# Group-normalised two-axis state-space convolution with a per-channel skip term

A Trainium2 kernel in raw Bass, and a series of changes to it. Each change is traced through the code, then its result is given.

Five engine queues run side by side and are ordered only by explicit semaphores. A setup phase builds the per-channel kernel rows: sine and exponential tables in `tab`, sums over modes in `p_mode`, a copy to `gb`, transposes into `p_rows`, and scaled fp16 halves in `v16`, which go through `v_dram` and come back as overlapping rows in `W`. The main phase steps through 128 half units in 8 turns of 16 steps, the middle turns in a hardware loop. Each step normalises and splits `x` into high and low fp16 parts, forms `first_product` in `z_ps`, splits that, forms `second_product` in `y_ps` and adds the skip term in `t_sb`. The sync queue loads `x` and `W` and stores the results against counts such as `u_done`, `s2_done` and `y_free`.

## The inputs

The reference program's inputs, by name, type and shape:

~~~text
x: float32 [2, 128, 256, 256]
L0_conv_D: float32 [1, 128]
L0_conv_A_re0: float32 [128, 64]
L0_conv_A_im0: float32 [128, 64]
L0_conv_C_re0: float32 [2, 128, 64]
L0_conv_C_im0: float32 [2, 128, 64]
L0_conv_log_dt0: float32 [128]
L0_conv_A_re1: float32 [128, 64]
L0_conv_A_im1: float32 [128, 64]
L0_conv_C_re1: float32 [2, 128, 64]
L0_conv_C_im1: float32 [2, 128, 64]
L0_conv_log_dt1: float32 [128]
~~~

## The kernel

This version passes the check below. Parts that the changes do not touch are left out, as marked.

~~~python
import math
from contextlib import ExitStack
import concourse.bass as bass
from concourse import mybir
ALU = mybir.AluOpType
ACT = mybir.ActivationFunctionType
AX = mybir.AxisListType
F32 = mybir.dt.float32
F16 = mybir.dt.float16
I32 = mybir.dt.int32
P = 128
B, C, L = 2, 128, 256
N = 64
GC = 4
G = C // GC
UNITS = G * B
PAIRS = UNITS * 2
LOW, HIGH = 32, 8
U_SCALE = 64.0
T_SCALE = float(2 ** 15)
Z_SCALE = 2.0 ** -15
Y_SCALE = 1.0 / (U_SCALE * T_SCALE * Z_SCALE * T_SCALE)
GN_EPS = 1e-5
TINY = 1e-30
MAGIC = 1.5 * 2 ** 23
TWO_PI = 2.0 * math.pi
# ... lines 27 to 31 left out
SPLIT_LEAD = 3
VAR_LEAD = 4
MEAN_LEAD = 8
STAT_LEAD = 12
BODY = 16
W_COLS = L + 2
def conv_block(nc, x, D, A_re, A_im, C_re, C_im, log_dt, out):
    x_v = x.rearrange("b (g c) (p s) w -> b g p c (s w)", c=GC, s=2)
    out_v = out.rearrange("b (g c) (p s) w -> b g p c (s w)", c=GC, s=2)
    v_dram = nc.dram_tensor("v_rows", [C, 4, 2 * L], F16, kind="Internal")
    y_dram = nc.dram_tensor("y_factor", [2, C // 2], F32, kind="Internal")
    ctx = ExitStack()
    with ctx:
        def sb(name, shape, dt=F32, where=ctx):
            return where.enter_context(nc.sbuf_tensor(name, shape, dt))
        def pb(name, shape, where=ctx):
            return where.enter_context(nc.psum_tensor(name, shape, F32))
        def sem(name):
            return ctx.enter_context(nc.semaphore(name))
        x_lo = sb("x_lo", [P, 4, GC, 2 * L])
        W = sb("W", [P, 2, GC * 4, W_COLS], F16)
# ... lines 53 to 87 left out
        sin1 = sb("sin1", [P, 2 * N], where=gen)
        sinh = sb("sinh", [P, 2 * N], where=gen)
        wk = sb("wk", [P, 3, 2 * N], where=gen)
        kw = sb("kw", [P, 12, 2 * N], where=gen)
        kc = sb("kc", [P, 6, 2, 2 * N], where=gen)
        mod_lo = sb("mod_lo", [P, LOW, 2 * P], where=gen)
        tab = sb("tab", [P, LOW + HIGH, 2 * P], where=gen)
        g_a = whole
        g_b = mod_lo[:, 16:32, :].rearrange("p (c a) h -> p c a h", c=2)
        gb = tab[:, 20:24, :].rearrange("p t h -> p (t h)").rearrange("p (h c a) -> p h c a", c=2, a=HIGH)
        H2 = C // 2
        g32 = tab[0:H2, 24:32, :].rearrange("p t h -> p (t h)").rearrange("p (r m) -> p r m", r=4)
        v16 = tab[0:H2, 32:40, :].rearrange("p t h -> p (t h)").bitcast(F16).rearrange(
            "p (r l m) -> p r l m", r=4, l=2)
        gabs = tab[0:H2, 18:20, :].rearrange("p t h -> p (t h)")
        l1 = sb("l1", [H2, 4], where=gen)
        rl1 = sb("rl1", [H2, 4], where=gen)
        yf = sb("yf", [H2, 2], where=gen)
        gen.close()
# ... lines 107 to 114 left out
        p_turn = pb("p_turn", [P, 4, 512], where=genp)
        p_mode = pb("p_mode", [P, C // 2, 2 * HIGH], where=genp)
        p_kturn = p_mode[:, :, :].rearrange("p h m -> p (h m)")
        genp.close()
# ... lines 119 to 198 left out
        TURNS = PAIRS // BODY
        def exists(it, j):
            return not isinstance(it, int) or 0 <= BODY * it + j < PAIRS
        def least(value):
            return max(value, 0) if isinstance(value, int) else value
        def x_tile(v):
            return x_lo[:, v] if v < 4 else x_hi[:, v - 4]
        def run_steps(eng, step):
            for j in range(-1, BODY):
                step(0, j)
            with eng.Fori(1, TURNS - 1) as it:
                for j in range(BODY):
                    step(it, j)
            for j in range(BODY):
                step(TURNS - 1, j)
        v_view = g32[:, :, :].rearrange("p (e x) (d a b) -> p e x d a b", e=2, d=2, a=HIGH)
        def row_parts(c):
            for a in range(2):
                dst = v_view[:, :, a, c, :, :].rearrange("p e a b -> p a e b")
                if c == 0:
                    dst = dst[:, ::-1, :, ::-1]
                yield dst, p_rows[:, c, :, 64 * a:64 * a + 64].rearrange("p a (e b) -> p a e b", e=2)
        @block.sync
        def _(sp):
            with nc.allow_non_contiguous_dma(reason="two numbers per channel"):
                for a in range(2):
                    sp.dma_start(ldt[:, a:a + 1], log_dt[a].rearrange("(h o) -> h o", o=1)).then_inc(s_ldt, 16)
            for a in range(2):
                sp.dma_start(a_in[:, 0, a, :], A_re[a]).then_inc(s_a, 16)
                sp.dma_start(a_in[:, 1, a, :], A_im[a]).then_inc(s_a, 16)
            for a in range(2):
                sp.dma_start(c_in[:, 0, :, a, :], C_re[a].rearrange("c h n -> h c n")).then_inc(s_c, 16)
                sp.dma_start(c_in[:, 1, :, a, :], C_im[a].rearrange("c h n -> h c n")).then_inc(s_c, 16)
            def load_x(v, g):
                sp.dma_start(x_tile(v), x_v[v % 2, g]).then_inc(x_loaded[v], 16)
            def w_rows(g, first, last):
                return bass.AP(v_dram, g * (GC * 4 * 2 * L) + first * (2 * L), [[2, P], [2 * L, last - first], [1, W_COLS]])
            def load_w(slot, g):
                sp.dma_start(W[:, slot, :, :], w_rows(g, 0, GC * 4)).then_inc(w_loaded[slot], 16)
            load_x(0, 0)
            sp.dma_start(d_bc[:, :], D.partition_broadcast(P)).then_inc(s_dbc, 16)
            for v in range(1, 4):
                load_x(v, v // 2)
            sp.wait_ge(s_mode, 1)
            load_x(4, 2)
            load_x(5, 2)
            v_rows = v_dram.ap().rearrange("(e h) r m -> e h (r m)", e=2)
            for e in range(2):
                sp.wait_ge(s_v16, 2 * e + 2)
                sp.dma_start(v_rows[e], v16[:, 2 * e:2 * e + 2, :, :].rearrange("h a l m -> h (a l m)")
                             ).then_inc(s_vout[e], 16)
            sp.wait_ge(s_vout[0], 16)
            sp.dma_start(W[:, 0, 0:8, :], w_rows(0, 0, 8)).then_inc(s_wfirst, 16)
            sp.wait_ge(s_yf, 1)
            with nc.allow_non_contiguous_dma(reason="one number per channel"):
                sp.dma_start(y_dram.ap().rearrange("e h -> h e"), yf[:, :]).then_inc(s_yout, 16)
            sp.dma_start(W[:, 0, 8:16, :], w_rows(0, 8, 16)).then_inc(w_loaded[0], 16)
            sp.wait_ge(s_yout, 16)
            sp.dma_start(y_bc[:, :], y_dram.ap().rearrange("e h -> (e h)").partition_broadcast(P)
                         ).then_inc(s_ybc, 16)
            load_x(6, 3)
            load_w(1, 1)
            load_x(7, 3)
            sp.wait_ge(s_vout[1], 16)
            def store(it, v):
                sp.wait_ge(y_free, it * (2 * BODY) + 4 * v + 6)
                sp.dma_start(out_v[v % 2, it * 4 + v // 2], t_sb[:, v % 4, :, :]).then_inc(stored[v % 4], 16)
            def unit(it, v, first, last):
                if not last:
                    sp.wait_ge(u_done, it * BODY + 2 * v + 2)
                    sp.wait_ge(t_done, it * BODY + 2 * v + 2)
                    load_x(v, it * 4 + 4 + v // 2)
                if v or not first:
                    store(it, v - 1)
                if v % 2 == 0 and not (first and v == 0) and not (last and v == 6):
                    sp.wait_ge(s2_done, it * (2 * BODY) + 4 * v)
                    load_w((v // 2 + 1) % 2, it * 4 + v // 2 + 1)
            for v in range(8):
# ... lines 277 to 282 left out
            for c in (0, 2):
                sp.wait_ge(y_free, 2 * PAIRS + c)
                sp.dma_start(out_v[1, G - 1, :, c:c + 2], t_sb[:, 3, c:c + 2, :]).then_inc(stored[3], 16)
            for v in range(4):
                sp.wait_ge(stored[v], 32 * TURNS + (16 if v == 3 else 0))
        @block.gpsimd
        def _(pool):
            pool.memset(ident[:, :], 0.0).then_inc(s_const, 1)
            pool.memset(ones[:, :], 1.0 / P).then_inc(s_const, 1)
            pool.memset(eps_gn[:, :], GN_EPS).then_inc(s_const, 1)
            pool.wait_ge(s_const, 3)
            pool.affine_select(out=ident[:, :], in_=ident[:, :], compare_op=ALU.not_equal, fill=1.0,
# ... lines 295 to 299 left out
            def after(*instructions):
                for ins in instructions:
                    ins.then_inc(s_k, 1)
                count[0] += len(instructions)
                pool.wait_ge(s_k, count[0])
            def tt(out, a, b, op):
                return pool.tensor_tensor(out, a, b, op)
            k = [kw[:, i, :] for i in range(12)]
# ... lines 308 to 311 left out
            def both(row):
                return row.unsqueeze(1).to_broadcast([P, 2, 2 * N])
            pool.wait_ge(s_a, 64)
            after(tt(k[0], a_re, a_re, ALU.mult), tt(k[1], a_im, a_im, ALU.mult))
            after(tt(k[2], k[0], k[1], ALU.add))
            pool.tensor_scalar(k[2], k[2], 0.5, 0.0, ALU.mult, ALU.add).then_inc(s_den, 1)
            pool.wait_ge(s_c, 64)
            after(tt(kc[:, 0], c_re, both(a_re), ALU.mult), tt(kc[:, 1], c_im, both(a_im), ALU.mult),
                  tt(kc[:, 2], c_re, both(a_im), ALU.mult), tt(kc[:, 3], c_im, both(a_re), ALU.mult))
            after(tt(kc[:, 4], kc[:, 0], kc[:, 1], ALU.add), tt(kc[:, 5], kc[:, 2], kc[:, 3], ALU.subtract))
            pool.wait_ge(s_turned, 1)
            pool.wait_ge(s_phase, 2)
            pool.nop(nofuse=True)
            for c in (2, 4):
                for i in range(8):
                    pool.tensor_scalar(tab[:, 8 * c + i, :], turned[:, 0:2, :].rearrange("p a h -> p (a h)"),
                                       float(8 * (c - 1) + i), phase[:, 0:1], ALU.mult, ALU.add).then_inc(s_pturns, 1)
            pool.wait_ge(s_rden, 1)
            after(tt(kc[:, 4], kc[:, 4], both(k[2]), ALU.mult),
                  tt(kc[:, 5], kc[:, 5], both(k[2]), ALU.mult))
            pool.wait_ge(s_sin, 1)
            after(tt(k[3], sinh[:, :], sinh[:, :], ALU.mult))
            after(pool.tensor_scalar(k[3], k[3], -2.0, 0.0, ALU.mult, ALU.add))
            pool.wait_ge(s_em, 2)
            after(tt(k[4], ep[:, :], k[3], ALU.mult), tt(k[5], ep[:, :], sin1[:, :], ALU.mult))
            after(tt(k[4], k[4], em[:, :], ALU.add))
            after(tt(kc[:, 0], kc[:, 4], both(k[4]), ALU.mult), tt(kc[:, 1], kc[:, 5], both(k[5]), ALU.mult),
                  tt(kc[:, 2], kc[:, 5], both(k[4]), ALU.mult), tt(kc[:, 3], kc[:, 4], both(k[5]), ALU.mult))
            part = [kc[:, i].rearrange("p c (a n) -> p (c a) n", a=2) for i in range(4)]
            after(tt(srcs[:, 6:10, 0, :], part[0], part[1], ALU.add), tt(srcs[:, 10:14, 0, :], part[2], part[3], ALU.subtract))
            pool.tensor_scalar(srcs[:, 6:10, 1, :], srcs[:, 6:10, 0, :], -1.0, 0.0, ALU.mult, ALU.add).then_inc(s_ksrc, 1)
            pool.tensor_copy(srcs[:, 10:14, 1, :], srcs[:, 10:14, 0, :]).then_inc(s_ksrc, 1)
            pool.wait_ge(s_whole, 1)
            tt(tab[:, 8:16, :], tab[:, 8:16, :], whole[:, 1], ALU.subtract).then_inc(s_fpool, 1)
            pool.wait_ge(s_sine, 1)
            pool.wait_ge(s_mod, 8)
            tt(tab[:, 0:HIGH, P:2 * P], tab[:, 0:HIGH, P:2 * P], mod_hi[:, :, P:2 * P], ALU.mult).then_inc(s_ptab, 1)
            pool.wait_ge(s_frac, 4)
            pool.wait_ge(s_fpool, 1)
            pool.wait_ge(s_kturned, 2)
            for a in range(2):
                cols = slice(a * P, a * P + P)
                if a == 0:
                    pool.wait_ge(s_tab[0], 1)
                else:
                    pool.wait_ge(s_ptab, 1)
                for c in range(2):
                    k_a = turned[:, 6 + 2 * c + a, :]
                    tt(g_a[:, c, :, cols], tab[:, 0:HIGH, cols],
                       k_a.unsqueeze(1).to_broadcast([P, HIGH, P]), ALU.mult).then_inc(s_ga, 1)
                if a == 0:
                    for n, c in ((4, 1), (5, 4)):
                        pool.wait_ge(s_sine, n)
                        tt(tab[:, 8 * c:8 * c + 8, P:2 * P], tab[:, 8 * c:8 * c + 8, P:2 * P],
                           mod_lo[:, 8 * c - 8:8 * c, P:2 * P], ALU.mult).then_inc(s_ptab, 1)
            pool.wait_ge(s_dbc, 16)
            def newton(it, j):
                if j % 4 == 0 and exists(it, j + VAR_LEAD):
                    gg = (j + VAR_LEAD) // 4
                    q, n = gg % 2, it * 4 + gg
                    m, r = negm[:, q, :], nw[:, q, 6:8]
                    d = d_grp[:, q, :].unsqueeze(1).to_broadcast([P, 2, GC])
                    def wide(col):
                        return col.unsqueeze(2).to_broadcast([P, 2, GC])
# ... lines 376 to 380 left out
                    pool.wait_ge(nw_done, n * 6 + 2)
                    pool.nop(nofuse=True)
                    pool.tensor_scalar(nw[:, q, 4:6], nw[:, q, 2:4], -0.5, 1.5, ALU.mult, ALU.add).then_inc(nw_done, 1)
                    pool.wait_ge(nw_done, n * 6 + 3)
# ... lines 385 to 396 left out
                    pool.tensor_scalar(u_coef[:, gg % 4, :, :], nw[:, q, 6:10].rearrange("p (c u) -> p c u", c=2),
                                       U_SCALE, None, ALU.mult).then_inc(coef_done, 1)
            def split(it, j):
                if exists(it, j + SPLIT_LEAD):
                    jj = j + SPLIT_LEAD
                    n = it * BODY + jj
                    v, k, b = jj // 2 % 8, jj // 4 % 4, jj // 2 % 2
                    pool.wait_ge(xh_done, n + 1)
                    pool.wait_ge(s1_done, least(n - 3))
                    pool.tensor_tensor(xl[:, jj % 4], u_sb[:, jj % 4], xh[:, jj % 4], ALU.subtract
                                       ).then_inc(xl_done, 1)
                    pool.wait_ge(stored[v % 4], least(it * 32 + 16 * (jj // 8)))
                    pool.nop(nofuse=True)
                    for c in (2 * (jj % 2), 2 * (jj % 2) + 1):
                        ins = pool.tensor_scalar(t_sb[:, v % 4, c, :], x_tile(v)[:, c, :],
                                                 t_coef[:, k, 0, b, c:c + 1], t_coef[:, k, 1, b, c:c + 1],
                                                 ALU.mult, ALU.add)
                    ins.then_inc(t_done, 1)
            def y_factors(it, j):
                if j % 4 == 3 and exists(it, j + 1):
                    g = it * 4 + (j + 1) // 4
                    pool.tensor_copy(y_grp[:, (j + 1) // 4 % 4, :], y_bc[:, bass.ds(g * GC, GC)]
                                     ).then_inc(y_done, 1)
            def step(it, j):
                newton(it, j)
                if not (isinstance(it, int) and BODY * it + j < 0):
                    split(it, j)
                y_factors(it, j)
# ... lines 425 to 430 left out
        def _(act):
# ... lines 432 to 434 left out
            def copy_turned(rows):
                for r, e in rows:
                    act.activation(turned[:, r:e, :], p_turn[:, r // 4, 128 * (r % 4):128 * (r % 4) + 128 * (e - r)]
                                   .rearrange("p (r h) -> p r h", h=P), ACT.Copy).then_inc(s_turned, 1)
            act.wait_ge(s_turn, 1)
            copy_turned(((0, 4), (4, 6)))
            act.wait_ge(s_turned, 2)
            x_t = turned[:, 4:6, :].rearrange("p a h -> p (a h)")
            for b in range(HIGH):
                act.activation(mod_hi[:, b, :], x_t, ACT.Exp, scale=float(LOW * b)).then_inc(s_mod, 1)
            act.wait_ge(s_phase, 2)
            for b in range(16, 24):
                act.activation(tab[:, HIGH + b, :], turned[:, 0:2, :].rearrange("p a h -> p (a h)"),
                               ACT.Identity, scale=float(b), bias=phase[:, 0:1]).then_inc(s_turns, 1)
            for b in range(LOW):
                act.activation(mod_lo[:, b, :], x_t, ACT.Exp, scale=float(b)).then_inc(s_mod, 1)
            for c in (0, 2, 3, 1, 4):
                if c == 1:
                    act.wait_ge(s_fpool, 1)
                else:
                    act.wait_ge(s_frac, max(c, 1))
                part = tab[:, 8 * c:8 * c + 8, :]
                act.activation(part, part, ACT.Sin, scale=TWO_PI).then_inc(s_sine, 1)
                if c == 3:
                    act.wait_ge(s_kturn, 1)
                    for i in range(2):
                        act.activation(turned[:, 6 + 4 * i:10 + 4 * i, :].rearrange("p r h -> p (r h)"),
                                       p_kturn[:, 512 * i:512 * i + 512], ACT.Copy).then_inc(s_kturned, 1)
            def root(it, j):
                if j % 4 == 0 and exists(it, j + VAR_LEAD):
                    gg = (j + VAR_LEAD) // 4
                    q, n = gg % 2, it * 4 + gg
                    ps = 8 * ((gg + 1) % 2)
                    act.wait_ge(stat_ps, n + 2)
                    act.activation(ve[:, q, :], st_ps[:, ps + 4:ps + 6], ACT.Identity, bias=eps_gn[:, 0:1]
                                   ).then_inc(ve_done, 1)
                    act.wait_ge(ve_done, n + 1)
                    act.activation(sd[:, q, :], ve[:, q, :], ACT.Sqrt).then_inc(sd_done, 1)
            def deviation(it, j):
                if j % 4 == 0 and exists(it, j + MEAN_LEAD):
                    gg = (j + MEAN_LEAD) // 4
                    q, n = gg % 2, it * 4 + gg
                    means = st_ps[:, 8 * q:8 * q + 4].rearrange("p (u s) -> p u s", s=2)[:, :, 0]
                    act.wait_ge(stat_ps, n + 1)
                    act.activation(negm[:, q, :], means, ACT.Copy, scale=-1.0).then_inc(negm_done, 1)
                    act.wait_ge(negm_done, n + 1)
                    for u in range(2):
                        act.activation(sq[:, q, u:u + 1], st[:, q, 2 * u:2 * u + 1], ACT.Square,
                                       bias=negm[:, q, u:u + 1]).then_inc(dev_done, 1)
                    act.wait_ge(dev_done, n * 4 + 2)
                    for u in range(2):
                        act.activation(st[:, 1 - q, 4 + u:5 + u], sq[:, q, u:u + 1], ACT.Identity,
                                       bias=st[:, q, 2 * u + 1:2 * u + 2]).then_inc(dev_done, 1)
            def split(it, j):
                if exists(it, j + SPLIT_LEAD):
                    jj = j + SPLIT_LEAD
                    m = it * BODY + jj
                    v, k, b = jj // 2 % 8, jj // 4 % 4, jj // 2 % 2
                    act.wait_ge(coef_done, it * (3 * 4) + (3 * (jj // 4) + 3))
                    act.wait_ge(xl_done, least(m - 3))
                    c = 2 * (jj % 2)
                    act.activation(u_sb[:, jj % 4],
                                   x_tile(v)[:, c:c + 2, :].rearrange("p c (s q t) -> p (c s) t q", s=2, t=2),
                                   ACT.Identity, bias=u_coef[:, k, 1, b:b + 1], scale=u_coef[:, k, 0, b:b + 1]
                                   ).then_inc(u_done, 1)
                    act.wait_ge(u_done, m + 1)
                    act.wait_ge(s1_done, least(m - 3))
                    act.activation(xh[:, jj % 4], u_sb[:, jj % 4], ACT.Copy).then_inc(xh_done, 1)
            def z_hi(it, j):
                if exists(it, j + 1):
                    m = it * BODY + j
                    z = (j + 1) % 2
                    act.wait_ge(s1_done, m + 2)
                    act.wait_ge(s2_done, least(m * 2))
                    act.activation(zh[:, z], z_ps[:, z].rearrange("p i (a r t) -> p (i a) t r", a=2, t=2)
                                   [:, :, ::-1, ::-1], ACT.Copy, scale=Z_SCALE).then_inc(zh_done, 1)
            def step(it, j):
                root(it, j)
                if not (isinstance(it, int) and BODY * it + j < 0):
                    split(it, j)
                z_hi(it, j)
                deviation(it, j)
            act.activation(sd[:, 1, 0:1], eps_gn[:, 0:1], ACT.Sqrt)
            act.wait_ge(s_mode, 1)
            act.activation(gb, p_mode[:, :, :], ACT.Copy).then_inc(s_gb, 1)
            deviation(0, -MEAN_LEAD)
            act.wait_ge(s_rows, 2)
            for dst, src in row_parts(1):
                act.activation(dst, src, ACT.Copy).then_inc(s_g32b, 1)
            act.wait_ge(s_g32, 2)
            act.wait_ge(s_g32b, 2)
            for n, r in enumerate((1, 3)):
                if n:
                    act.wait_ge(s_l1, n)
                act.activation(gabs, g32[:, r, :], ACT.Abs, accum_out=l1[:, r:r + 1]).then_inc(s_l1, 1)
            for n, r in enumerate((0, 2)):
                act.wait_ge(s_rl1, n + 1)
                act.activation(v16[:, r, 0, :], g32[:, r, :], ACT.Copy, scale=rl1[:, r:r + 1]).then_inc(s_hi, 1)
                if n == 0:
                    root(0, -VAR_LEAD)
            split(0, -3)
            act.wait_ge(s_mean1, 1)
            deviation(0, -VAR_LEAD)
            for j in (-2, -1):
                split(0, j)
            run_steps(act, step)
        @block.tensor
        def _(pe):
            def partition_sums(it, j):
                if j % 4 == 0 and exists(it, j + VAR_LEAD) or j == -MEAN_LEAD:
                    gg = (j + MEAN_LEAD) // 4
                    q, n = gg % 2, it * 4 + gg
                    if exists(it, j + MEAN_LEAD):
                        pe.wait_ge(agg_done, n * 2 + 2)
                    if exists(it, j + VAR_LEAD):
                        pe.wait_ge(dev_done, n * 4)
                    pe.matmul(st_ps[:, 8 * q:8 * q + 6], ones[:, :], st[:, q, :], start=True, stop=True
                              ).then_inc(stat_ps, 1)
            def first_product(it, j):
                if exists(it, j + 1):
                    jj = j + 1
                    w = jj // 4 % 2
                    if isinstance(it, int) and it == 0 and jj == 0:
                        pe.wait_ge(s_wfirst, 16)
                    elif isinstance(it, int) and it == 0 and jj == 1:
                        pe.wait_ge(w_loaded[0], 16)
# ... lines 561 to 563 left out
                    for i in range(2):
                        row = 4 * (2 * (jj % 2) + i)
                        for t in range(2):
                            n_mm = 0
                            for s in range(2):
                                for u, half in ((xh, 0), (xh, 1), (xl, 0)):
                                    ins = pe.matmul(z_ps[:, jj % 2, i, L * t:L * t + L], u[:, jj % 4, 2 * i + s, t, :],
                                                    W[:, w, row + half, s:s + L], start=n_mm == 0, stop=n_mm == 5)
                                    n_mm += 1
                    ins.then_inc(s1_done, 1)
            def second_product(it, j):
                if exists(it, j):
                    w = j // 4 % 2
                    pe.wait_ge(zl_done, it * BODY + j + 1)
                    for i in range(2):
                        row = 4 * (2 * (j % 2) + i) + 2
                        pe.wait_ge(y_free, it * (2 * BODY) + 2 * j + i + 1)
                        for s in range(2):
                            n_mm = 0
                            for t in range(2):
                                for z, half in ((zh, 0), (zh, 1), (zl, 0)):
                                    ins = pe.matmul(y_ps[:, i, L * s:L * s + L], z[:, j % 2, 2 * i + t, s, :],
                                                    W[:, w, row + half, t:t + L], start=n_mm == 0, stop=n_mm == 5)
                                    n_mm += 1
                        ins.then_inc(s2_done, 1)
            def keep_clock_up(n):
                for _ in range(n):
                    pe.matmul(warm_ps[:, :], ident[:, :], turned[:, 0:4, :].rearrange("p r h -> p (r h)"),
                              start=True, stop=True)
            pe.wait_ge(s_const, 6)
            pe.wait_ge(s_st, 1)
            pe.wait_ge(s_srcs, 4)
            for r in range(6):
                ins = pe.transpose(p_turn[:, r // 4, 128 * (r % 4):128 * (r % 4) + 128],
                                   srcs[:, r].rearrange("p a n -> p (a n)"), ident[:, :])
            ins.then_inc(s_turn, 1)
            pe.wait_ge(s_ksrc, 2)
            for r in range(8):
                ins = pe.transpose(p_kturn[:, 128 * r:128 * r + 128],
                                   srcs[:, 6 + r].rearrange("p a n -> p (a n)"), ident[:, :])
            ins.then_inc(s_kturn, 1)
            pe.wait_ge(s_turned, 2)
            for a in range(2):
                if a == 0:
                    pe.wait_ge(s_tab[0], 1)
                else:
                    pe.wait_ge(s_ptab, 1)
                for i in range(2):
                    ins = pe.matmul(p_turn[:, 2 * a + i, :].rearrange("p (b h) -> p b h", h=P), swap[:, :],
                                    tab[:, 4 * i:4 * i + 4, a * P:a * P + P], start=True, stop=True)
                ins.then_inc(s_swap, 1)
            keep_clock_up(3)
            pe.wait_ge(s_kturned, 2)
            for a in range(2):
                pe.wait_ge(s_tab[a], 5 if a == 0 else 2)
                if a == 1:
                    pe.wait_ge(s_ptab, 3)
                pe.wait_ge(s_g, a + 1)
                for h in range(C):
                    q, hs = 32 * (2 * a + h // (C // 2)), h % (C // 2)
                    ins = pe.matmul(p_mode[q:q + 32, hs, :], tab[:, HIGH:, a * P + h],
                                    g_b[:, :, :, a * P + h], start=True, stop=True)
            ins.then_inc(s_mode, 1)
            partition_sums(0, -MEAN_LEAD)
            pe.wait_ge(s_gb, 1)
            for c in range(2):
                for a in range(HIGH):
                    ins = pe.transpose(p_rows[:, c, a, :], gb[:, :, c, a], ident[:, :])
                ins.then_inc(s_rows, 1)
            pe.wait_ge(dev_done, 4)
            pe.matmul(st_ps[:, 12:14], ones[:, :], st[:, 1, 4:6], start=True, stop=True).then_inc(stat_ps, 1)
            pe.wait_ge(agg_done, 4)
            pe.wait_ge(ve_done, 1)
            pe.matmul(st_ps[:, 8:12], ones[:, :], st[:, 1, 0:4], start=True, stop=True).then_inc(s_mean1, 1)
            pe.wait_ge(s_v16, 2)
            keep_clock_up(5)
            pe.wait_ge(s_g32b, 2)
            pe.wait_ge(s_g32, 2)
            def step(it, j):
                partition_sums(it, j)
                first_product(it, j)
                second_product(it, j)
            run_steps(pe, step)
        @block.vector
        def _(dve):
            count = [0]
            def chain(ins):
                count[0] += 1
                ins.then_inc(s_v, 1)
                dve.wait_ge(s_v, count[0])
            def exp_parts(src, res, power, w):
                k, r = w
                chain(dve.tensor_scalar(r, src, -87.0, 88.0, ALU.max, ALU.min))
                chain(dve.tensor_scalar(k, r, 1.0 / math.log(2.0), MAGIC, ALU.mult, ALU.add))
                chain(dve.tensor_scalar(k, k, MAGIC, None, ALU.subtract))
                chain(dve.scalar_tensor_tensor(r, k, -LN2_HI, r, ALU.mult, ALU.add))
                chain(dve.scalar_tensor_tensor(r, k, -LN2_LO, r, ALU.mult, ALU.add))
                chain(dve.tensor_scalar(power.bitcast(I32), k, 127.0, float(2 ** 23), ALU.add, ALU.mult))
                chain(dve.tensor_scalar(res, r, 1.0 / 5040.0, None, ALU.mult))
                for f in (720.0, 120.0, 24.0, 6.0, 2.0, 1.0):
                    chain(dve.scalar_tensor_tensor(res, res, 1.0 / f, r, ALU.add, ALU.mult))
            def sums(it, j):
                if exists(it, j + STAT_LEAD):
# ... lines 667 to 672 left out
                    if c == 2:
                        dve.wait_ge(bn_done, it * (2 * BODY) + 2 * jj + 2)
                        dve.nop(nofuse=True)
                        dve.bn_aggr(st[:, q, 2 * u:2 * u + 2], bst[:, q, u].rearrange("p c s -> p (c s)")
                                    ).then_inc(agg_done, 1)
            def root_reciprocal(it, j):
                if j % 4 == 0 and exists(it, j + VAR_LEAD):
                    gg = (j + VAR_LEAD) // 4
                    dve.wait_ge(sd_done, it * 4 + gg + 1)
                    dve.reciprocal(r0[:, gg % 2, :], sd[:, gg % 2, :]).then_inc(rec_done, 1)
            w0, w1, w2 = (wk[:, i, :] for i in range(3))
            dve.memset(phase[0:N, :], 0.25).then_inc(s_phase, 1)
            dve.memset(phase[N:P, :], 0.0).then_inc(s_phase, 1)
            dve.memset(st[:, 0, 4:6], 0.0).then_inc(s_st, 1)
            dve.wait_ge(s_ldt, 32)
            exp_parts(ldt[:, :], dt[:, :], dt_pow[:, :], (wk[:, 0, 0:2], wk[:, 1, 0:2]))
# ... lines 689 to 717 left out
            for c in range(5):
# ... lines 719 to 729 left out
                if c == 1:
                    dve.tensor_scalar(whole[:, 1], part, MAGIC, MAGIC, ALU.add, ALU.subtract).then_inc(s_whole, 1)
                else:
                    chain(dve.tensor_scalar(whole[:, 0], part, MAGIC, MAGIC, ALU.add, ALU.subtract))
                    dve.tensor_tensor(part, part, whole[:, 0], ALU.subtract).then_inc(s_frac, 1)
                    dve.wait_ge(s_frac, max(c, 1))
            e_x = p_turn[:, :, :].rearrange("p (a i) (b h) -> p a (i b) h", a=2, h=P)
            dve.wait_ge(s_mod, 40)
            def table(a, c, n):
                cols = slice(a * P, a * P + P)
                dve.wait_ge(s_sine, n)
                part = tab[:, 8 * c:8 * c + 8, cols]
                m = mod_hi[:, :, cols] if c == 0 else mod_lo[:, 8 * c - 8:8 * c, cols]
                dve.tensor_tensor(part, part, m, ALU.mult).then_inc(s_tab[a], 1)
            table(0, 0, 1)
            table(0, 2, 2)
# ... lines 746 to 748 left out
            for a in range(2):
                cols = slice(a * P, a * P + P)
                if a == 0:
                    dve.wait_ge(s_tab[0], 5)
                else:
                    table(1, 2, 2)
                    table(1, 3, 3)
                    dve.wait_ge(s_tab[1], 2)
                    dve.wait_ge(s_ptab, 3)
                dve.wait_ge(s_swap, a + 1)
                dve.wait_ge(s_kturned, 2)
                for c in range(2):
                    k_b = turned[:, 10 + 2 * c + a, :]
                    ins = dve.tensor_tensor(g_b[:, c, :, cols], e_x[:, a, :, :],
                                            k_b.unsqueeze(1).to_broadcast([P, HIGH, P]), ALU.mult)
                chain(ins)
                dve.wait_ge(s_ga, 2 * a + 2)
                dve.tensor_tensor(g_b[:, :, :, cols], g_b[:, :, :, cols], g_a[:, :, :, cols], ALU.add
# ... lines 767 to 770 left out
            for dst, src in row_parts(0):
                dve.tensor_copy(dst, src).then_inc(s_g32, 1)
            dve.wait_ge(s_g32, 2)
            dve.wait_ge(s_g32b, 2)
            for e in range(2):
                r = 2 * e
                rows = slice(r, r + 2)
                dve.tensor_reduce(l1[:, r:r + 1], g32[:, r, :], AX.X, ALU.add, apply_absolute_value=True
                                  ).then_inc(s_l1v, 1)
                dve.wait_ge(s_l1v, e + 1)
                dve.wait_ge(s_l1, e + 1)
                chain(dve.tensor_scalar(l1[:, rows], l1[:, rows], TINY, None, ALU.max))
                chain(dve.reciprocal(rl1[:, rows], l1[:, rows]))
                dve.tensor_scalar(rl1[:, rows], rl1[:, rows], T_SCALE, None, ALU.mult).then_inc(s_rl1, 1)
                dve.wait_ge(s_rl1, e + 1)
                chain(dve.tensor_scalar(v16[:, r + 1, 0, :], g32[:, r + 1, :], rl1[:, r + 1:r + 2], None, ALU.mult))
                for row in (r + 1, r):
                    if row == r:
                        dve.wait_ge(s_hi, e + 1)
                    dve.scalar_tensor_tensor(v16[:, row, 1, :], g32[:, row, :], rl1[:, row:row + 1],
                                             v16[:, row, 0, :], ALU.mult, ALU.subtract).then_inc(s_v16, 1)
                if e == 0:
                    root_reciprocal(0, -VAR_LEAD)
            l1_v = l1[:, :].rearrange("p (e x) -> p x e", e=2)
            dve.scalar_tensor_tensor(yf[:, :], l1_v[:, 0, :], Y_SCALE, l1_v[:, 1, :], ALU.mult, ALU.mult
                                     ).then_inc(s_yf, 1)
            dve.engine_nop().then_inc(y_free, 2)
            for j in (-4, -3, -2):
                sums(0, j)
            def z_lo(it, j):
                if exists(it, j + 1):
                    k = (j + 1) % 2
                    dve.wait_ge(zh_done, it * BODY + j + 2)
                    z_v = z_ps[:, k].rearrange("p i (a r t) -> p (i a) t r", a=2, t=2)
                    for s in range(2):
                        ins = dve.scalar_tensor_tensor(zl[:, k, :, s, :], z_v[:, :, 1 - s, ::-1], Z_SCALE,
                                                       zh[:, k, :, s, :], ALU.mult, ALU.subtract)
                    ins.then_inc(zl_done, 1)
            def results(it, j):
                if exists(it, j):
                    v, k = j // 2 % 4, j // 4
                    dve.wait_ge(t_done, it * BODY + j + 1)
                    dve.wait_ge(y_done, it * 4 + j // 4 + 1)
                    for i in range(2):
                        c = 2 * (j % 2) + i
                        t_v = t_sb[:, v, c, :].rearrange("p (s w) -> p s w", s=2)
                        y_v = y_ps[:, i, :].rearrange("p (s w) -> p s w", s=2)[:, :, ::-1]
                        dve.wait_ge(s2_done, it * (2 * BODY) + 2 * j + i + 1)
                        dve.scalar_tensor_tensor(t_v, y_v, y_grp[:, k, c:c + 1], t_v,
                                                 ALU.mult, ALU.add).then_inc(y_free, 1)
            def step(it, j):
                sums(it, j)
                root_reciprocal(it, j)
                z_lo(it, j)
                results(it, j)
            run_steps(dve, step)
    return nc
_INS = ["x", "L0_conv_D", "L0_conv_A_re0", "L0_conv_A_re1", "L0_conv_A_im0", "L0_conv_A_im1",
        "L0_conv_C_re0", "L0_conv_C_re1", "L0_conv_C_im0", "L0_conv_C_im1",
        "L0_conv_log_dt0", "L0_conv_log_dt1"]
def kernel(**inputs):
# ... lines 832 to 836 left out
    for name in _INS:
        a = np.ascontiguousarray(inputs[name])
        arrays[f"in_{name}"] = a
        args.append(nc.dram_tensor(f"in_{name}", a.shape, mybir.dt.from_np(a.dtype), kind="ExternalInput").ap())
    out = nc.dram_tensor("out", (B, C, L, L), F32, kind="ExternalOutput").ap()
# ... lines 842 to 846 left out
~~~

## The check

Each version is built for the chip and then run in the instruction-level simulator with its race detector on. The run must end, and the outputs must be finite and agree with the reference within bounds. A version can fail by a data race (a PSUM bank conflict among them), a semaphore race, a deadlock, NaN or inf, wrong values, a read of memory that it has not written, or a refusal by the build. The simulator fills memory that was never written with NaN and refuses most reads of bytes that still belong to an earlier tile.

## Change 1, to the kernel above

~~~diff
--- before.py
+++ after.py
@@ -239,7 +239,7 @@
             sp.dma_start(d_bc[:, :], D.partition_broadcast(P)).then_inc(s_dbc, 16)
             for v in range(1, 4):
                 load_x(v, v // 2)
-            sp.wait_ge(s_mode, 1)
+            sp.wait_ge(s_mode, 2)
             load_x(4, 2)
             load_x(5, 2)
             v_rows = v_dram.ap().rearrange("(e h) r m -> e h (r m)", e=2)
@@ -247,8 +247,9 @@
                 sp.wait_ge(s_v16, 2 * e + 2)
                 sp.dma_start(v_rows[e], v16[:, 2 * e:2 * e + 2, :, :].rearrange("h a l m -> h (a l m)")
                              ).then_inc(s_vout[e], 16)
-            sp.wait_ge(s_vout[0], 16)
-            sp.dma_start(W[:, 0, 0:8, :], w_rows(0, 0, 8)).then_inc(s_wfirst, 16)
+                if e == 0:
+                    sp.wait_ge(s_vout[0], 16)
+                    sp.dma_start(W[:, 0, 0:8, :], w_rows(0, 0, 8)).then_inc(s_wfirst, 16)
             sp.wait_ge(s_yf, 1)
             with nc.allow_non_contiguous_dma(reason="one number per channel"):
                 sp.dma_start(y_dram.ap().rearrange("e h -> h e"), yf[:, :]).then_inc(s_yout, 16)
@@ -515,12 +516,16 @@
                 z_hi(it, j)
                 deviation(it, j)
             act.activation(sd[:, 1, 0:1], eps_gn[:, 0:1], ACT.Sqrt)
-            act.wait_ge(s_mode, 1)
-            act.activation(gb, p_mode[:, :, :], ACT.Copy).then_inc(s_gb, 1)
+            for i in range(2):
+                hs = slice(32 * i, 32 * i + 32)
+                act.wait_ge(s_mode, i + 1)
+                act.activation(gb[:, hs], p_mode[:, hs, :].rearrange("p h (c a) -> p h c a", c=2), ACT.Copy
+                               ).then_inc(s_gb, 1)
             deviation(0, -MEAN_LEAD)
             act.wait_ge(s_rows, 2)
             for dst, src in row_parts(1):
                 act.activation(dst, src, ACT.Copy).then_inc(s_g32b, 1)
+            root(0, -VAR_LEAD)
             act.wait_ge(s_g32, 2)
             act.wait_ge(s_g32b, 2)
             for n, r in enumerate((1, 3)):
@@ -531,8 +536,7 @@
                 act.wait_ge(s_rl1, n + 1)
                 act.activation(v16[:, r, 0, :], g32[:, r, :], ACT.Copy, scale=rl1[:, r:r + 1]).then_inc(s_hi, 1)
                 if n == 0:
-                    root(0, -VAR_LEAD)
-            split(0, -3)
+                    split(0, -3)
             act.wait_ge(s_mean1, 1)
             deviation(0, -VAR_LEAD)
             for j in (-2, -1):
@@ -619,13 +623,15 @@
                 if a == 1:
                     pe.wait_ge(s_ptab, 3)
                 pe.wait_ge(s_g, a + 1)
-                for h in range(C):
-                    q, hs = 32 * (2 * a + h // (C // 2)), h % (C // 2)
+                for n in range(C):
+                    hs, e = n // 2, n % 2
+                    h, q = e * (C // 2) + hs, 32 * (2 * a + e)
                     ins = pe.matmul(p_mode[q:q + 32, hs, :], tab[:, HIGH:, a * P + h],
                                     g_b[:, :, :, a * P + h], start=True, stop=True)
-            ins.then_inc(s_mode, 1)
+                    if a == 1 and n % 64 == 63:
+                        ins.then_inc(s_mode, 1)
             partition_sums(0, -MEAN_LEAD)
-            pe.wait_ge(s_gb, 1)
+            pe.wait_ge(s_gb, 2)
             for c in range(2):
                 for a in range(HIGH):
                     ins = pe.transpose(p_rows[:, c, a, :], gb[:, :, c, a], ident[:, :])
@@ -636,7 +642,7 @@
             pe.wait_ge(ve_done, 1)
             pe.matmul(st_ps[:, 8:12], ones[:, :], st[:, 1, 0:4], start=True, stop=True).then_inc(s_mean1, 1)
             pe.wait_ge(s_v16, 2)
-            keep_clock_up(5)
+            keep_clock_up(4)
             pe.wait_ge(s_g32b, 2)
             pe.wait_ge(s_g32, 2)
             def step(it, j):
@@ -777,6 +783,8 @@
                 rows = slice(r, r + 2)
                 dve.tensor_reduce(l1[:, r:r + 1], g32[:, r, :], AX.X, ALU.add, apply_absolute_value=True
                                   ).then_inc(s_l1v, 1)
+                if e == 0:
+                    root_reciprocal(0, -VAR_LEAD)
                 dve.wait_ge(s_l1v, e + 1)
                 dve.wait_ge(s_l1, e + 1)
                 chain(dve.tensor_scalar(l1[:, rows], l1[:, rows], TINY, None, ALU.max))
@@ -789,8 +797,6 @@
                         dve.wait_ge(s_hi, e + 1)
                     dve.scalar_tensor_tensor(v16[:, row, 1, :], g32[:, row, :], rl1[:, row:row + 1],
                                              v16[:, row, 0, :], ALU.mult, ALU.subtract).then_inc(s_v16, 1)
-                if e == 0:
-                    root_reciprocal(0, -VAR_LEAD)
             l1_v = l1[:, :].rearrange("p (e x) -> p x e", e=2)
             dve.scalar_tensor_tensor(yf[:, :], l1_v[:, 0, :], Y_SCALE, l1_v[:, 1, :], ALU.mult, ALU.mult
                                      ).then_inc(s_yf, 1)
~~~

The change interleaves the `p_mode` matmuls so that each half signals `s_mode` and is copied to `gb` separately, and it moves `root`, `root_reciprocal` and `split(0, -3)` earlier. Two things are to be checked: whether the part of `tab` under `gb[:, 0:32]` has no matmul left to read it when `s_mode` reaches 1, and whether the moved calls' waits on `stat_ps`, `sd_done` and `coef_done` form no cycle.

`gb` views `tab[:, 20:24, :]` as 64 rows of 16 numbers, so `gb[:, 0:32]` is 512 numbers: rows 20 and 21 of `tab`, all 256 columns. Each mode matmul reads `tab[:, HIGH:, a * P + h]`, rows 8 to 39 of one column. `s_mode` reaches 1 on the matmul with `a` 1 and `n` 63. Matmuls complete in program order (the Trainium skill, "TensorE: Matmul & The Clock Gate"), so that count vouches for `n` up to 63. At `n` 64, `h` is 32 and the matmul reads column 160, rows 20 and 21 included. The scalar queue, released by `act.wait_ge(s_mode, i + 1)` with `i` 0, overwrites those cells while 64 matmuls remain uncounted.

`root(0, -VAR_LEAD)` awaits `stat_ps` 2, which follows `s_gb` 2 and `dev_done` 4, both raised above it in the scalar queue. `root_reciprocal(0, -VAR_LEAD)` needs `sd_done` 1 from that root, and `split(0, -3)` comes after `s_rl1` 1, behind that reciprocal. These calls form no cycle, but the write to `tab` races with weights still to be read.

Verdict: it fails with a data race.

Result: the version failed with a data race.

~~~text
RaceCondition: Single-core race (core 0)
WRITE(tab) without proper synchronization with prior op READ(tab) which is PE instruction #214, but this WRITE is only synchronized with PE instructions through #213.
Prior Instruction I-2209 :  PE Matmult out=[dt.float32@p_mode_set+66048:[[1024, 32], [1, 16]]] in=[dt.float32@mod_lo_set+4256:[[8192, 128], [256, 16]], dt.float32@tab_set+2208:[[10240, 128], [256, 32]]] start_tensor_calc=True stop_tensor_calc=True tile_size=(128, 32) tile_position=(0, 64) 
Current Instruction I-1270 : ACT Activation wait:S[mode_sums_in_psum]>=1 out=[dt.float32@tab_set+5120:[[10240, 128], [1, 512]]] in=[dt.float32@p_mode_set:[[1024, 128], [1, 512]], 0, 1, 0] func=ActivationFunctionType.Copy  update:S[mode_sums_in_sbuf]++1
~~~

## Change 2, to the kernel above

~~~diff
--- before.py
+++ after.py
@@ -604,20 +604,16 @@
             ins.then_inc(s_kturn, 1)
             pe.wait_ge(s_turned, 2)
             for a in range(2):
-                if a == 0:
-                    pe.wait_ge(s_tab[0], 1)
-                else:
-                    pe.wait_ge(s_ptab, 1)
+                pe.wait_ge(s_tab[a], 1)
                 for i in range(2):
                     ins = pe.matmul(p_turn[:, 2 * a + i, :].rearrange("p (b h) -> p b h", h=P), swap[:, :],
                                     tab[:, 4 * i:4 * i + 4, a * P:a * P + P], start=True, stop=True)
                 ins.then_inc(s_swap, 1)
-            keep_clock_up(3)
             pe.wait_ge(s_kturned, 2)
             for a in range(2):
-                pe.wait_ge(s_tab[a], 5 if a == 0 else 2)
+                pe.wait_ge(s_tab[a], 5 if a == 0 else 3)
                 if a == 1:
-                    pe.wait_ge(s_ptab, 3)
+                    pe.wait_ge(s_ptab, 2)
                 pe.wait_ge(s_g, a + 1)
                 for h in range(C):
                     q, hs = 32 * (2 * a + h // (C // 2)), h % (C // 2)
~~~

The change makes the tensor queue wait on `s_tab[a]` before both swap matmuls, shifts one count from `s_ptab` to `s_tab[1]` before the mode matmuls, and drops `keep_clock_up(3)`. Two things are to be checked: whether `s_tab[1]` at 1 implies that `tab[:, 0:HIGH, P:2 * P]` already holds its product with `mod_hi`, and whether the increments of `s_tab[1]` reach 3.

`s_tab[1]` first rises in `table(1, 2, 2)`, which multiplies rows 16 to 23, while the two swap matmuls for `a` 1 together read rows 0 to 7. Their product with `mod_hi` is a gpsimd instruction ahead of the two `g_a` products for `a` 0. The vector queue waits for `s_ga` at 2 before it issues `table(1, 2, 2)`. Each Q7 core finishes its share before starting the next instruction, and completion needs all eight (the Trainium skill, "GPSIMD Engine Reference"), so the product is there.

Axis 1 has five blocks. The gpsimd queue multiplies 0, 1 and 4 and raises `s_ptab` three times; `table(1, 2, 2)` and `table(1, 3, 3)` raise `s_tab[1]` twice, which `dve.wait_ge(s_tab[1], 2)` then counts. The tensor queue now asks for 3 before the mode matmuls of `a` 1.

It stops there with `s_tab[1]` at 2, so `s_mode` stays 0. The scalar and sync queues stop at their waits for `s_mode` 1. The `p_rows` transposes stand behind the tensor queue's own stop, and the kernel deadlocks.

Verdict: it deadlocks.

Result: the version deadlocked.

~~~text
DeadlockException: Deadlock detected!
simulate(): machine quiescent with 17 timeline(s) still parked — deadlock:
  core 0 I-1270: parked on SemWait { wait: SyncWait { sync_type: semaphore, id: 133, ant_name: Some("mode_sums_in_psum"), wait_mode: sem_ge_imm, wait_value: Some(1), wait_reg: None }, receive_overhead_ns: 8 }
  core 0 I-1272: parked on DeviceAcquire { device: Engine { engine: Activation, component: WAIT_STAGE }, role: OTHER, parts: DeviceParts { mask: 65535, mode: 0 } }
  core 0 I-1274: parked on DeviceAcquire { device: Engine { engine: Activation, component: WAIT_STAGE }, role: OTHER, parts: DeviceParts { mask: 65535, mode: 0 } }
  core 0 I-1275: parked on DeviceAcquire { device: Engine { engine: Activation, component: WAIT_STAGE }, role: OTHER, parts: DeviceParts { mask: 65535, mode: 0 } }
[cut]
~~~

## Change 3, to the kernel above

~~~diff
--- before.py
+++ after.py
@@ -624,19 +624,18 @@
                     ins = pe.matmul(p_mode[q:q + 32, hs, :], tab[:, HIGH:, a * P + h],
                                     g_b[:, :, :, a * P + h], start=True, stop=True)
             ins.then_inc(s_mode, 1)
+            pe.wait_ge(s_st, 1)
             partition_sums(0, -MEAN_LEAD)
+            pe.wait_ge(dev_done, 4)
+            pe.matmul(st_ps[:, 12:14], ones[:, :], st[:, 1, 4:6], start=True, stop=True).then_inc(stat_ps, 1)
             pe.wait_ge(s_gb, 1)
             for c in range(2):
                 for a in range(HIGH):
                     ins = pe.transpose(p_rows[:, c, a, :], gb[:, :, c, a], ident[:, :])
                 ins.then_inc(s_rows, 1)
-            pe.wait_ge(dev_done, 4)
-            pe.matmul(st_ps[:, 12:14], ones[:, :], st[:, 1, 4:6], start=True, stop=True).then_inc(stat_ps, 1)
             pe.wait_ge(agg_done, 4)
             pe.wait_ge(ve_done, 1)
             pe.matmul(st_ps[:, 8:12], ones[:, :], st[:, 1, 0:4], start=True, stop=True).then_inc(s_mean1, 1)
-            pe.wait_ge(s_v16, 2)
-            keep_clock_up(5)
             pe.wait_ge(s_g32b, 2)
             pe.wait_ge(s_g32, 2)
             def step(it, j):
~~~

The change moves the tensor queue's `dev_done` wait and its matmul into `st_ps[:, 12:14]` ahead of the `gb` transposes, adds a wait on `s_st`, and drops the `s_v16` wait with `keep_clock_up(5)`. Two things are to be checked: whether the scalar queue brings `dev_done` to 4 without needing `s_rows`, and whether the remaining waits order `first_product` after every access to memory it reuses.

`partition_sums(0, -MEAN_LEAD)` raises `stat_ps` to 1 before the moved wait. The scalar queue passes `s_mode` 1, copies `gb` and runs `deviation(0, -MEAN_LEAD)`, whose waits are `stat_ps` 1, `negm_done` 1 and its own `dev_done` 2. Its two loops raise `dev_done` by 2 each, and `act.wait_ge(s_rows, 2)` stands below. So `dev_done` reaches 4 before any transpose is needed. By then the means have been read from `st_ps`, and `st[:, 1, 4:6]`, which the moved matmul reads, is written. The added `s_st` wait repeats one already passed at the top.

`keep_clock_up(5)` reads `ident` and `turned` and writes `warm_ps`, so its removal only takes accesses away. `s_g32b` 2 and `s_g32` 2 place `first_product` after all four copies out of `p_rows`; `s_gb` 1 covers the read of `p_mode`, and `s_g` 2 the reads of `p_turn` through `e_x`. The `s_v16` order also survives: `first_product` awaits `s_wfirst` 16, whose load follows `s_vout[0]` 16, whose store follows `s_v16` 2. Both places hold.

Verdict: it passes the check.

Result: the version passed the check.
